# Edge round: window loads (`rel_row`, `win3`, `win`) moved from the Activation queue to the SP queue, two steps ahead, interleaved with the kept-row stores

A Trainium2 kernel in raw Bass, reviewed for correctness before it was run.

## The reference

~~~python
import numpy as np
import jax
import jax.numpy as jnp
def _softmax(x, axis=-1):
    return jax.nn.softmax(x, axis=axis)
def _gelu(x):
    return jax.nn.gelu(x, approximate=True)
def _silu(x):
    return jax.nn.silu(x)
def _sigmoid(x):
    return jax.nn.sigmoid(x)
def _layernorm(x, axis=-1, eps=1e-05):
    m = jnp.mean(x, axis=axis, keepdims=True)
    v = jnp.var(x, axis=axis, keepdims=True)
    return (x - m) / jnp.sqrt(v + eps)
def _scatter_add(tgt, idx, src, axis=0):
    return tgt.at[idx].add(src)
def _segment_sum(src, seg, n):
    return jax.ops.segment_sum(src, seg, n)
kernel_name = 'mk_gnn_preln_d2_gnn_r8_6cdd21'
def setup_inputs(seed: int=0):
    np.random.seed(seed)
    _w = jnp.asarray
    def _rec_inputs():
        import jax
        import jax.numpy as jnp
        _gk = jax.random.key(seed)
        x = -0.000202 + 1 * jax.random.normal(jax.random.fold_in(_gk, 1), (6250, 128), jnp.float32)
        _s = jax.random.randint(jax.random.fold_in(_gk, 2), (100000,), 0, 6250, jnp.int32)
        _d = jax.random.randint(jax.random.fold_in(_gk, 3), (100000,), 0, 6250, jnp.int32)
        _loop = jnp.arange(6250, dtype=jnp.int32)
        src = jnp.concatenate([_s, _d, _loop])
        dst = jnp.concatenate([_d, _s, _loop])
        _o = jnp.argsort(dst, stable=True)
        src = src[_o]
        dst = dst[_o]
        return (x, src, dst)
    x, src, dst = _rec_inputs()
    def _L0_gnn_setup():
        import jax, jax.numpy as jnp
        import numpy as np
        N, D, E, EDIM, HID = (6250, 128, 62500, 64, 128)
        LN_EPS = 1e-05
        def _layernorm(x, g, b):
            m = jnp.mean(x, axis=-1, keepdims=True)
            v = jnp.mean(jnp.square(x - m), axis=-1, keepdims=True)
            return (x - m) * jax.lax.rsqrt(v + LN_EPS) * g + b
        def _gcn(x, W, b, row, col, ew):
            xw = x @ W
            deg = jax.ops.segment_sum(ew, col, num_segments=N) + 1.0
            dinv = jax.lax.rsqrt(deg)
            norm = dinv[row] * ew * dinv[col]
            agg = jax.ops.segment_sum(norm[:, None] * xw[row], col, num_segments=N)
            agg = agg + (dinv * dinv)[:, None] * xw
            return agg + b
        key = jax.random.key(seed)
        ks = jax.random.split(key, 24)
        def lin(k, fi, fo):
            return jax.random.normal(k, (fi, fo), jnp.float32) / np.sqrt(fi)
        return {'x': jax.random.normal(ks[0], (N, D), jnp.float32), 'edge_index': jax.random.randint(ks[1], (2, E), 0, N, jnp.int32), 'W1': lin(ks[2], D, D), 'b1': jnp.zeros((D,), jnp.float32), 'W2': lin(ks[3], D, D), 'b2': jnp.zeros((D,), jnp.float32), 'ln1_g': jnp.ones((D,), jnp.float32), 'ln1_b': jnp.zeros((D,), jnp.float32), 'ln2_g': jnp.ones((D,), jnp.float32), 'ln2_b': jnp.zeros((D,), jnp.float32), 'ei_w1': lin(ks[4], 2 * D, EDIM), 'ei_b1': jnp.zeros((EDIM,), jnp.float32), 'ei_w2': lin(ks[5], EDIM, EDIM), 'ei_b2': jnp.zeros((EDIM,), jnp.float32), 'eu_w1': lin(ks[6], 2 * D + EDIM, HID), 'eu_b1': jnp.zeros((HID,), jnp.float32), 'eu_w2': lin(ks[7], HID, EDIM), 'eu_b2': jnp.zeros((EDIM,), jnp.float32), 'lne_g': jnp.ones((EDIM,), jnp.float32), 'lne_b': jnp.zeros((EDIM,), jnp.float32), 'ew_w': lin(ks[8], EDIM, 1), 'ew_b': jnp.zeros((1,), jnp.float32)}
    _L0_gnn_all = _L0_gnn_setup()
    _L0_gnn_in = {k: v for k, v in _L0_gnn_all.items() if k in ('W1', 'b1', 'W2', 'b2', 'ln1_g', 'ln1_b', 'ln2_g', 'ln2_b', 'ei_w1', 'ei_b1', 'ei_w2', 'ei_b2', 'eu_w1', 'eu_b1', 'eu_w2', 'eu_b2', 'lne_g', 'lne_b', 'ew_w', 'ew_b')}
    del _L0_gnn_all
    def _L1_gnn_setup():
        import jax, jax.numpy as jnp
        import numpy as np
        N_NODES = 6250
        N_EDGES = 75000
        IN_FEATS = 128
        OUT_FEATS = 128
        EPS = 1e-12
        key = jax.random.key(seed)
        k_h, k_w, k_b, k_s, k_d = jax.random.split(key, 5)
        h = jax.random.normal(k_h, (N_NODES, IN_FEATS), dtype=jnp.float32)
        W = jax.random.normal(k_w, (2 * IN_FEATS, OUT_FEATS), dtype=jnp.float32) * 0.05
        b = jax.random.normal(k_b, (OUT_FEATS,), dtype=jnp.float32) * 0.05
        src = jax.random.randint(k_s, (N_EDGES,), 0, N_NODES, dtype=jnp.int32)
        dst = jax.random.randint(k_d, (N_EDGES,), 0, N_NODES, dtype=jnp.int32)
        return {'h': h, 'W': W, 'b': b, 'src': src, 'dst': dst}
    _L1_gnn_all = _L1_gnn_setup()
    _L1_gnn_in = {k: v for k, v in _L1_gnn_all.items() if k in ('W', 'b')}
    del _L1_gnn_all
    return {'x': x, 'src': src, 'dst': dst, 'L0_gnn_W1': _L0_gnn_in['W1'], 'L0_gnn_b1': _L0_gnn_in['b1'], 'L0_gnn_W2': _L0_gnn_in['W2'], 'L0_gnn_b2': _L0_gnn_in['b2'], 'L0_gnn_ln1_g': _L0_gnn_in['ln1_g'], 'L0_gnn_ln1_b': _L0_gnn_in['ln1_b'], 'L0_gnn_ln2_g': _L0_gnn_in['ln2_g'], 'L0_gnn_ln2_b': _L0_gnn_in['ln2_b'], 'L0_gnn_ei_w1': _L0_gnn_in['ei_w1'], 'L0_gnn_ei_b1': _L0_gnn_in['ei_b1'], 'L0_gnn_ei_w2': _L0_gnn_in['ei_w2'], 'L0_gnn_ei_b2': _L0_gnn_in['ei_b2'], 'L0_gnn_eu_w1': _L0_gnn_in['eu_w1'], 'L0_gnn_eu_b1': _L0_gnn_in['eu_b1'], 'L0_gnn_eu_w2': _L0_gnn_in['eu_w2'], 'L0_gnn_eu_b2': _L0_gnn_in['eu_b2'], 'L0_gnn_lne_g': _L0_gnn_in['lne_g'], 'L0_gnn_lne_b': _L0_gnn_in['lne_b'], 'L0_gnn_ew_w': _L0_gnn_in['ew_w'], 'L0_gnn_ew_b': _L0_gnn_in['ew_b'], 'L1_gnn_W': _L1_gnn_in['W'], 'L1_gnn_b': _L1_gnn_in['b']}
def reference(x, src, dst, L0_gnn_W1, L0_gnn_b1, L0_gnn_W2, L0_gnn_b2, L0_gnn_ln1_g, L0_gnn_ln1_b, L0_gnn_ln2_g, L0_gnn_ln2_b, L0_gnn_ei_w1, L0_gnn_ei_b1, L0_gnn_ei_w2, L0_gnn_ei_b2, L0_gnn_eu_w1, L0_gnn_eu_b1, L0_gnn_eu_w2, L0_gnn_eu_b2, L0_gnn_lne_g, L0_gnn_lne_b, L0_gnn_ew_w, L0_gnn_ew_b, L1_gnn_W, L1_gnn_b):
    import jax
    import jax.numpy as jnp
    def _L0_gnn_ref(x, edge_index, W1, b1, W2, b2, ln1_g, ln1_b, ln2_g, ln2_b, ei_w1, ei_b1, ei_w2, ei_b2, eu_w1, eu_b1, eu_w2, eu_b2, lne_g, lne_b, ew_w, ew_b):
        import jax, jax.numpy as jnp
        import numpy as np
        N, D, E, EDIM, HID = (6250, 128, 62500, 64, 128)
        LN_EPS = 1e-05
        def _layernorm(x, g, b):
            m = jnp.mean(x, axis=-1, keepdims=True)
            v = jnp.mean(jnp.square(x - m), axis=-1, keepdims=True)
            return (x - m) * jax.lax.rsqrt(v + LN_EPS) * g + b
        def _gcn(x, W, b, row, col, ew):
            xw = x @ W
            deg = jax.ops.segment_sum(ew, col, num_segments=N) + 1.0
            dinv = jax.lax.rsqrt(deg)
            norm = dinv[row] * ew * dinv[col]
            agg = jax.ops.segment_sum(norm[:, None] * xw[row], col, num_segments=N)
            agg = agg + (dinv * dinv)[:, None] * xw
            return agg + b
        row, col = (edge_index[0], edge_index[1])
        e_in = jnp.concatenate([x[row], x[col]], axis=-1)
        ef = jax.nn.relu(e_in @ ei_w1 + ei_b1) @ ei_w2 + ei_b2
        ew = jax.nn.sigmoid(ef @ ew_w + ew_b)[:, 0]
        out1 = _layernorm(jax.nn.gelu(_gcn(x, W1, b1, row, col, ew), approximate=False), ln1_g, ln1_b)
        cat = jnp.concatenate([out1[row], out1[col], ef], axis=-1)
        ef = _layernorm(ef + (jax.nn.relu(cat @ eu_w1 + eu_b1) @ eu_w2 + eu_b2), lne_g, lne_b)
        ew = jax.nn.sigmoid(ef @ ew_w + ew_b)[:, 0]
        out2 = _layernorm(jax.nn.gelu(_gcn(out1, W2, b2, row, col, ew), approximate=False), ln2_g, ln2_b)
        return out2
    def _L1_gnn_ref(h, W, b, src, dst):
        import jax, jax.numpy as jnp
        import numpy as np
        N_NODES = 6250
        N_EDGES = 75000
        IN_FEATS = 128
        OUT_FEATS = 128
        EPS = 1e-12
        n = h.shape[0]
        msg_sum = jax.ops.segment_sum(h[src], dst, num_segments=n)
        deg = jax.ops.segment_sum(jnp.ones_like(src, dtype=h.dtype), dst, num_segments=n)
        c = msg_sum / jnp.maximum(deg, 1.0)[:, None]
        bundle = jnp.concatenate([h, c], axis=1) @ W + b
        norm = jnp.maximum(jnp.linalg.norm(bundle, axis=1, keepdims=True), EPS)
        return jax.nn.relu(bundle / norm)
    edge_index = jnp.stack([src, dst])
    h = jnp.maximum(_layernorm(x, axis=-1), 0.0)
    x = x + _L0_gnn_ref(h, edge_index, L0_gnn_W1, L0_gnn_b1, L0_gnn_W2, L0_gnn_b2, L0_gnn_ln1_g, L0_gnn_ln1_b, L0_gnn_ln2_g, L0_gnn_ln2_b, L0_gnn_ei_w1, L0_gnn_ei_b1, L0_gnn_ei_w2, L0_gnn_ei_b2, L0_gnn_eu_w1, L0_gnn_eu_b1, L0_gnn_eu_w2, L0_gnn_eu_b2, L0_gnn_lne_g, L0_gnn_lne_b, L0_gnn_ew_w, L0_gnn_ew_b)
    h = jnp.maximum(_layernorm(x, axis=-1), 0.0)
    x = x + _L1_gnn_ref(h, L1_gnn_W, L1_gnn_b, src, dst)
    return x
_drawn_inputs = setup_inputs
def setup_inputs(seed=0):
    import zlib
    import numpy as np
    out = dict(_drawn_inputs(seed))
    spreads = {'L0_gnn_b1': (0.0, 0.1),
     'L0_gnn_b2': (0.0, 0.1),
     'L0_gnn_ln1_g': (1.0, 0.2),
     'L0_gnn_ln1_b': (0.0, 0.1),
     'L0_gnn_ln2_g': (1.0, 0.2),
     'L0_gnn_ln2_b': (0.0, 0.1),
     'L0_gnn_ei_b1': (0.0, 0.8),
     'L0_gnn_ei_b2': (0.0, 0.8),
     'L0_gnn_eu_b1': (0.0, 0.8),
     'L0_gnn_eu_b2': (0.0, 0.8),
     'L0_gnn_lne_g': (1.0, 0.6),
     'L0_gnn_lne_b': (0.0, 0.8)}
    factors = {'L0_gnn_ei_w1': 3.021,
     'L0_gnn_ei_w2': 3.189,
     'L0_gnn_eu_w1': 7.071,
     'L0_gnn_eu_w2': 7.791,
     'L0_gnn_ew_w': 2.731,
     'L1_gnn_b': 8.0}
    for name, (base, spread) in spreads.items():
        noise = np.random.default_rng([zlib.crc32(name.encode()), seed]).standard_normal(out[name].shape)
        drawn = base * np.exp(spread * noise) if base else spread * noise
        out[name] = jnp.asarray(drawn.astype(out[name].dtype))
    for name, factor in factors.items():
        out[name] = (out[name] * factor).astype(out[name].dtype)
    return out
~~~

## The kernel before

This version passed the check below.

Parts that the change does not touch are left out, as marked.

~~~python
import concourse.bass as bass
from concourse import mybir
from contextlib import ExitStack
F32 = mybir.dt.float32
I32 = mybir.dt.int32
BF16 = mybir.dt.bfloat16
F16 = mybir.dt.float16
ALU = mybir.AluOpType
ACT = mybir.ActivationFunctionType
AXX = mybir.AxisListType.X
ds = bass.ds
SP = mybir.EngineType.SP
DVE = mybir.EngineType.DVE
POOL = mybir.EngineType.Pool
ACTE = mybir.EngineType.Activation
def build(nc, x, src, dst, W1, b1, W2, b2, ln1_g, ln1_b, ln2_g, ln2_b, ei_w1, ei_b1, ei_w2, ei_b2,
          eu_w1, eu_b1, eu_w2, eu_b2, lne_g, lne_b, ew_w, ew_b, L1_W, L1_b, out):
    P = 128
    N, D = x.shape
    E = src.shape[0]
    NT = -(-N // P)
    NPAD = NT * P
    FULL = N // NT
    REST = N - FULL * NT
    SUB = 4
    GE = SUB * P
    U = 4
    G = -(-E // (GE * U)) * U
    STEPS = G // U
    EPAD = G * GE
    GP = STEPS
    WIN = 32
    MAXR = N // WIN + 1
    NALL = NPAD + WIN
    SW = 32
    SMAXR = N // SW + 1
    HP = P // 2
    HT = NPAD // HP
    CW = 11
    CGE = 2 * P
    CG = 26
    CB = -(-E // (CGE * CG))
    CMAXR = N // CW + 1
    CT = 25
    CELLS = NT * CW
    CN = CG * CW
    QG = G * GE // CGE
    assert SUB * SW == P and STEPS % 4 == 1 and SUB * HT <= 512
    assert CB * CG <= QG and CB % 2 == 1 and CG % 2 == 0 and CGE <= 256
    ED = ei_w2.shape[0]
    WE = ED + WIN
    TRI = 3 * WIN
    PR = ED + D
    K = G * SUB
    CREDIT = 4
    LN_EPS = 1e-5
# ... lines 57 to 59 left out
    with ctx:
        sb = lambda n, s, d=F32: ctx.enter_context(nc.sbuf_tensor(n, s, d))
        sem = lambda n: ctx.enter_context(nc.semaphore(n))
        dram = lambda n, s, d=F32: nc.dram_tensor(n, s, d, kind="Internal").ap()
# ... lines 64 to 217 left out
        pb = lambda n: ctx.enter_context(nc.psum_tensor(n, [P, 512], F32))
# ... lines 219 to 318 left out
        GROW = U * GE
        FILL = 4
        SLOTS = U * SUB
        NF = SLOTS // FILL
        QS = GROW // CGE
        TB = GE // P
        CHUNKS = [(c * TB, min(TB, NT - c * TB)) for c in range(-(-NT // TB))]
        NC = len(CHUNKS)
        PIECES = [(0, 3 * TB), (3 * TB, 6 * TB), (6 * TB, 9 * TB), (9 * TB, NT)]
        piece_of = lambda t: min(t // (3 * TB), 3)
        LAST_OF = [3, 6, 9, NC]
# ... lines 330 to 335 left out
        ROUND = 1.5 * 2.0 ** 23
# ... lines 337 to 362 left out
        EFULL = (GP - 1) * GROW
        col = lambda v: v.rearrange("(p o) -> p o", o=1)
        wide = lambda v, n: v.rearrange("(o d) -> o d", o=1).broadcast_to([P, n])
        LANES = (112, 120, 124, 126, FULL)
        X_PARTS = [16 * (len(LANES) + (a < REST)) for a, _ in PIECES]
# ... lines 368 to 376 left out
        with nc.Block() as block:
# ... lines 378 to 415 left out
            def _(sp):
# ... lines 417 to 430 left out
                sp.dma_start(tab_q[NPAD:NALL, :, :], zeros[:, 0:3 * ED // 2].bitcast(BF16).rearrange("p (k f) -> p k f", k=3)
                             ).then_inc(s_store, 16)
                sp.dma_start(tab_s[NPAD:NALL, :], zeros[:, 0:D]).then_inc(s_store, 16)
                sp.wait_ge(s_rel, 6 + U)
                sp.dma_start(base_d.rearrange("(p u) -> p u", p=GP), gint[:, 0:U]).then_inc(s_store, 16)
                sp.dma_start(span_d.rearrange("(p u) -> p u", p=GP), gint[:, U:2 * U]).then_inc(s_span, 16)
                sp.dma_start(rel_d.rearrange("(p e) -> p e", p=GP), gdst).then_inc(s_store, 16)
                sp.wait_ge(s_relq, 6 + QS)
                sp.dma_start(cbase_d.rearrange("(p q) -> p q", p=GP), cint[:, 0:QS]).then_inc(s_store, 16)
# ... lines 440 to 571 left out
            def _(dve):
# ... lines 573 to 625 left out
                def biased(c):
                    a, n = CHUNKS[c]
                    dve.wait_ge(s_proj, c + 1)
                    nc.vector.tensor_tensor(big[:, a:a + n, :], pu[c % 2][:, 0:n * P].rearrange("p (t f) -> p t f", f=P),
                                            pq_bias[:, :].unsqueeze(1).broadcast_to([P, n, P]), ALU.add).then_inc(s_tab, 1)
                src_link = chain(dve, s_srcq)
                statistics(0)
# ... lines 633 to 713 left out
        def reset_windows(clear_weights=False, clear_rows=0, clear_bank=None):
            with nc.Block() as block:
# ... lines 716 to 720 left out
                def _(dve):
# ... lines 722 to 725 left out
                    if clear_weights:
                        nc.vector.memset(ew[:, :], 0.0)
                    if clear_bank is not None:
                        nc.vector.memset(clear_bank[0:WIN + 1, 0:U * WIN], 0.0)
                    if clear_rows:
                        nc.vector.memset(acc[0:clear_rows, :], 0.0)
            end_stage()
        def next_windows(dve, link):
# ... lines 734 to 736 left out
            link(nc.vector.tensor_scalar(base_sb[:, 0:G], base_sb[:, 0:G], WIN, NPAD, ALU.add, ALU.min))
        def keep_rows(sp, rows, it, par, k, u, keep):
            sp.wait_ge(s_gat[par][u], 16 * SUB * (k + 1))
            sp.dma_start(kept_d[ds(it * U + u, 1), :, :].rearrange("o p (j d) -> (o p) j d", d=D),
                         rows[:, par, u, :, keep:keep + D]).then_inc(s_keep[par][u], 16)
        def gather_rows(pool, rows, table, width, free):
            def indices_of_two(it, k, half, first, n=2):
                if not first:
                    for s in range(2):
                        for u in range(U):
                            pool.wait_ge(s_gat[s][u], 16 * SUB * (k - 1))
                    pool.nop(nofuse=True)
                nc.gpsimd.tensor_copy(idx[:, 2 * half:2 * half + n, :].rearrange("p s c -> p (s c)"),
                                      idx_all[:, ds(it * U * SUB, n * U * SUB)]).then_inc(s_idx, 1)
                pool.wait_ge(s_idx, k + 1)
                pool.nop(nofuse=True)
            def step(it, par, k, half, first):
                for u in range(U):
                    if not first:
                        pool.wait_ge(free, done((it - 2) * U + u))
                        pool.nop(nofuse=True)
                        pool.wait_ge(s_keep[par][u], 16 * k)
                        pool.nop(nofuse=True)
                    for j in range(SUB):
                        pool.indirect_dma_start(
                            out=rows[:, par, u, j, 0:width], out_offset=None, in_=table,
                            in_offset=bass.IndirectOffsetOnAxis(ap=idx[:, 2 * half + par, u * SUB + j:u * SUB + j + 1], axis=0)
                        ).then_inc(s_gat[par][u], 16)
            def two(it, k, half, first):
                indices_of_two(it, k, half, first)
                step(it, 0, k, half, first)
                step(it + 1, 1, k, half, first)
            two(0, 0, 0, True)
            indices_of_two(2, 1, 1, True)
            step(2, 0, 1, 1, False)
            step(3, 1, 1, 1, False)
            with pool.Fori(0, (STEPS - 5) // 4) as q:
                two(4 * q + 4, 2 * q + 2, 0, False)
                two(4 * q + 6, 2 * q + 3, 1, False)
            indices_of_two(STEPS - 1, STEPS // 2, 0, False, 1)
            step(STEPS - 1, 0, STEPS // 2, 0, False)
        def bases_of(eng, it):
            return nc.values_load_multi_w_load_instructions(
                base_sb[0:1, ds(it * U, U)], engines=(eng,), min_val=0, max_val=NALL - WIN)[1]
        def edge_round(update):
            width = PR if update else ED
            rows = rows_again if update else rows_first
            gtab = tab_pr if update else tab_p
            used = s_u if update else s_t
            LOADED = 48 if update else 32
            LINKS = 8
            with nc.Block() as block:
                @block.sync
                def _(sp):
                    def step(it, par, k):
                        for u in range(U):
                            keep_rows(sp, rows, it, par, k, u, width)
                    if not update:
                        rows_of = lambda d_: d_.rearrange("(p t) f -> p t f", t=NT)
                        sp.dma_start(rows_of(tab_pr)[:, :, 0:ED], big[:, :, 0:ED]).then_inc(s_store, 16)
                    with sp.Fori(0, STEPS // 2) as q:
                        step(2 * q, 0, q)
                        step(2 * q + 1, 1, q)
                    step(STEPS - 1, 0, STEPS // 2)
                    if not update:
                        sp.wait_ge(s_store, 16)
                    for u in range(U):
                        sp.wait_ge(s_keep[0][u], 16 * (STEPS // 2 + 1))
                        sp.wait_ge(s_keep[1][u], 16 * (STEPS // 2))
                @block.gpsimd
                def _(pool):
                    gather_rows(pool, rows, gtab, width + D, used)
                @block.vector
                def _(dve):
                    def hotT_of(it, par, k, u):
                        i = it * U + u
                        dve.wait_ge(s_win[par][u], LOADED * (k + 1))
                        dve.wait_ge(s_t, done(i - 2))
                        nc.vector.tensor_scalar(hot3[:, u % 2, :], rel_row[:, par, u, :],
                                                iota_third[0:TRI, 0:1], None, ALU.is_equal)
                        dve.wait_ge(s_z, done(i - U))
                        nc.vector.tensor_scalar(
                            tT[ED:WE, u, :], rel_rows[ED:WE, par, u, :],
                            iota_col[ED:WE, 0:1], None, ALU.is_equal).then_inc(s_hotT, 1)
                    def take_z(it, par, u):
                        i = it * U + u
                        if update:
                            dve.wait_ge(s_z, done(i))
                            z = pz[u % 2][:, 0:SUB * (ED + 1)].rearrange("p (j f) -> p j f", f=ED + 1)
                            for j in range(SUB):
                                nc.vector.bn_stats(st16[:, u * SUB + j, :], z[:, j, 0:ED])
                            nc.vector.tensor_copy(zw16[:, u * SUB:(u + 1) * SUB], z[:, :, ED]).then_inc(s_zcp, 1)
                        else:
                            dve.wait_ge(s_z, done(i))
                            dve.wait_ge(s_zcp, done(i - 2))
                            q = pz[u % 2][:, 0:SUB * ED].rearrange("p (j f) -> p j f", f=ED)
                            nc.vector.tensor_tensor(te[:, u % 2, :, :], rows[:, par, u, :, 0:ED], q, ALU.add
                                                    ).then_inc(s_t, 1)
                            dve.wait_ge(s_t, done(i))
                            nc.vector.scalar_tensor_tensor(te[:, u % 2, :, :].rearrange("p j f -> p (j f)"),
                                                           te[:, u % 2, :, :].rearrange("p j f -> p (j f)"), 0.0,
                                                           wl4[:, :, :].rearrange("p j f -> p (j f)"),
                                                           ALU.max, ALU.mult).then_inc(s_relu, 1)
# ... lines 840 to 863 left out
                    def hot_of(it):
                        dve.wait_ge(s_sum, done(it - 1))
                        nc.vector.tensor_tensor(
                            hot[:, :, :], iota_row[:, :].unsqueeze(2).broadcast_to([P, WIN, U * SUB]),
                            rel[:, ds(it * U * SUB, U * SUB)].unsqueeze(1).broadcast_to([P, WIN, U * SUB]),
                            ALU.is_equal).then_inc(s_hot, 1)
                    def weigh_hot(it):
                        dve.wait_ge(s_sig, done(it))
                        dve.wait_ge(s_hot, done(it))
                        nc.vector.tensor_tensor(hotd[:, :, :], hot[:, :, :],
                                                wts[:, :].unsqueeze(1).broadcast_to([P, WIN, U * SUB]),
                                                ALU.mult).then_inc(s_hotd, 1)
                    def keep_weights(it):
                        dve.wait_ge(s_sig, done(it))
                        nc.vector.tensor_copy(rawz[:, ds(it * U * SUB, U * SUB)], wts[:, :]).then_inc(s_kept, 1)
                    def add(it, u, first):
                        i = it * U + u
                        dve.wait_ge(s_sum, done(it))
                        dve.wait_ge(s_acc, done(i - 1))
                        sums = 1 if update else WIN + 1
                        a = acc[0:sums, ds(first, WIN)]
                        nc.vector.tensor_tensor(a, a, pd[0][0:sums, u * WIN:(u + 1) * WIN], ALU.add).then_inc(s_acc, 1)
                    def step(it, par, k, behind, last):
                        if behind > 1:
                            keep_weights(it - 2)
                            firsts = bases_of(DVE, it - 2)
                        for u in range(U):
                            if update and not (last and u >= U - 2):
                                if u + 2 < U:
                                    hotT_of(it, par, k, u + 2)
                                else:
                                    hotT_of(it + 1, 1 - par, k + par, u + 2 - U)
                            if behind > 0 and u == U - 1:
                                weigh_hot(it - 1)
                            take_z(it, par, u)
                            if behind > 1 and u < 2:
                                add(it - 2, 2 * u, firsts[2 * u])
                                add(it - 2, 2 * u + 1, firsts[2 * u + 1])
                            if behind > 0 and u == 0:
                                hot_of(it - 1)
                            if behind > 0 and update and u == 1:
                                scale(it - 1)
                        if update:
# ... lines 907 to 916 left out
                    step(1, 1, 0, 1, False)
                    with dve.Fori(0, (STEPS - 3) // 2) as q:
                        step(2 * q + 2, 0, q + 1, 2, False)
                        step(2 * q + 3, 1, q + 1, 2, False)
# ... lines 921 to 923 left out
                    for it in (STEPS - 2, STEPS - 1):
                        keep_weights(it)
                        firsts = bases_of(DVE, it)
                        for u in range(U):
                            add(it, u, firsts[u])
                            if it < STEPS - 1 and u == 0:
                                hot_of(it + 1)
                                weigh_hot(it + 1)
                @block.tensor
                def _(pe):
                    def t_of(it, par, k, u):
# ... lines 935 to 938 left out
                        for j in range(SUB):
                            nc.tensor.matmul(pt[u % 2][0:ED, j * P:(j + 1) * P], rows[:, par, u, j, 0:ED],
                                             ident[:, :], start=(j == 0), stop=False, is_transpose=True,
                                             skip_group_check=True)
                        pe.wait_ge(s_urelu, done(i - 2))
                        for j in range(SUB):
                            nc.tensor.matmul(pu[u % 2][:, j * P:(j + 1) * P], rows[:, par, u, j, ED:PR],
                                             ident[:, :], start=(j == 0), stop=False, is_transpose=True,
                                             skip_group_check=True)
                        pe.wait_ge(s_hotT, done(i))
                        pe.nop(nofuse=True)
                        nc.tensor.matmul(pt[u % 2][0:ED, :], win3[:, par, u, :], hot3[:, u % 2, :],
                                         start=False, stop=True, skip_group_check=True).then_inc(s_t, 1)
                    def u_of(it, par, u):
                        i = it * U + u
                        pe.wait_ge(s_relu, done(i))
                        nc.tensor.matmul(pu[u % 2][:, :], win[0:WE, par, u, :], tT[0:WE, u, :],
                                         start=False, stop=True, skip_group_check=True).then_inc(s_u, 1)
                    def z_of(it, u):
                        i = it * U + u
                        pe.wait_ge(s_urelu if update else s_relu, done(i))
                        pe.wait_ge(s_zcp, done(i - 2))
                        for j in range(SUB):
                            if update:
                                o = pz[u % 2][:, j * (ED + 1):(j + 1) * (ED + 1)]
                                nc.tensor.matmul(o, tT[0:WE, u, j * P:(j + 1) * P], wz[0:WE, :], start=True, stop=False)
                                last = nc.tensor.matmul(o, uT[:, u % 2, j * P:(j + 1) * P], wv[:, :],
                                                        start=False, stop=True)
                            else:
                                last = nc.tensor.matmul(pz[u % 2][:, j:j + 1], tT[:, u, j * P:(j + 1) * P],
                                                        wl[:, :], start=True, stop=True)
                        last.then_inc(s_z, 1)
                    def degrees_of(it):
                        pe.wait_ge(s_hotd, done(it))
                        pe.wait_ge(s_acc, done(it * U - 1))
                        by_tile = lambda v: v.rearrange("p w (u j) -> p j u w", j=SUB)
                        if not update:
                            for j in range(SUB):
                                nc.tensor.matmul(pd[0][WIN:WIN + 1, 0:U * WIN], ones_half[:, :],
# ... lines 978 to 982 left out
                    def q_of(it, par, k, u):
                        i = it * U + u
                        pe.wait_ge(s_hotT, done(i))
                        pe.wait_ge(s_zcp, done(i - 2))
                        pe.wait_ge(s_gat[par][u], 16 * SUB * (k + 1))
                        pe.nop(nofuse=True)
                        for j in range(SUB):
                            last = nc.tensor.matmul(pz[u % 2][:, j * ED:(j + 1) * ED], hotT3[:, u, j * P:(j + 1) * P],
                                                    win3[:, par, u, :], start=True, stop=True)
                        last.then_inc(s_z, 1)
                    def step(it, par, k, first, last):
                        for u in range(U):
                            if not update:
                                q_of(it, par, k, u)
                            elif u < U - 1:
                                t_of(it, par, k, u + 1)
                                z_of(it, u)
                                u_of(it, par, u + 1)
                            elif not last:
                                t_of(it + 1, 1 - par, k + par, 0)
                                z_of(it, u)
                                u_of(it + 1, 1 - par, 0)
                            else:
                                z_of(it, u)
                        if not first:
                            degrees_of(it - 1)
                    for s_ in (s_z, s_sum) + ((s_t, s_u) if update else ()):
                        pe.sem_inc(s_, CREDIT)
                    if update:
                        t_of(0, 0, 0, 0)
                        u_of(0, 0, 0)
                    step(0, 0, 0, True, False)
                    with pe.Fori(0, (STEPS - 3) // 2) as q:
                        step(2 * q + 1, 1, q, False, False)
                        step(2 * q + 2, 0, q + 1, False, False)
                    step(STEPS - 2, 1, STEPS // 2 - 1, False, False)
                    step(STEPS - 1, 0, STEPS // 2, False, True)
                    degrees_of(STEPS - 1)
                @block.scalar
                def _(act):
                    for s_ in (s_sig,) + ((s_relu, s_urelu) if update else (s_hotT, s_sq)):
                        act.sem_inc(s_, CREDIT)
                    def windows_of(it, par, u, firsts):
                        i = it * U + u
                        act.dma_start(rel_row[:, par, u, :],
                                      rel_d[ds(i * GE, GE)].rearrange("(o e) -> o e", o=1)
                                      .broadcast_to([TRI, GE])).then_inc(s_win[par][u], 16)
                        act.dma_start(win3[:, par, u, :], tab_q[ds(firsts[u], WIN), :, :].rearrange("w k f -> (w k) f")
                                      ).then_inc(s_win[par][u], 16)
                        if update:
                            act.dma_start(win[ED:WE, par, u, :], tab_s[ds(firsts[u], WIN), :]).then_inc(s_win[par][u], 16)
                    def first_windows(it, par):
                        firsts = bases_of(ACTE, it)
                        for u in range(U):
                            windows_of(it, par, u, firsts)
                    def hotT_by_distance(it, par, k, u, firsts=None):
                        i = it * U + u
                        apart = uT[0:TRI, u % 2, :]
                        act.wait_ge(s_win[par][u], LOADED * (k + 1))
                        act.wait_ge(s_hotT, done(i - 2))
                        nc.scalar.activation(apart, rel_row[:, par, u, :], ACT.Square, bias=iota_third[0:TRI, 0:1],
                                             scale=-1.0).then_inc(s_sq, 1)
                        act.wait_ge(s_sq, done(i))
                        act.wait_ge(s_z, done(i - U))
                        nc.scalar.activation(hotT3[:, u, :], apart, ACT.Relu,
                                             bias=1.0, scale=-1.0).then_inc(s_hotT, 1)
                        if firsts is not None:
                            windows_of(it + 1, 1 - par, u, firsts)
                    def root_of(it):
                        act.wait_ge(s_dve, it * LINKS + 4)
                        nc.scalar.activation(v16[:, :], v16[:, :], ACT.Sqrt, bias=eps_ln[:, 0:1]).then_inc(s_sqrt, 1)
                    def weights_of(it):
                        if update:
                            act.wait_ge(s_dve, it * LINKS + 8)
                        else:
                            act.wait_ge(s_zcp, done(it * U + U - 1))
                        act.wait_ge(s_kept, done(it - 1))
                        act.wait_ge(s_hotd, done(it - 1))
                        nc.scalar.activation(wts[:, :], zl16[:, :], ACT.Sigmoid, bias=(zb if update else ewl)[:, 0:1],
                                             scale=-1.0 if update else 1.0).then_inc(s_sig, 1)
                    def relus(it, u):
                        i = it * U + u
                        act.wait_ge(s_t, done(i))
                        act.wait_ge(s_z, done(i - 2))
                        nc.scalar.activation(tT[0:ED, u, :], pt[u % 2][0:ED, :], ACT.Relu
                                             ).then_inc(s_relu, 1)
                        act.wait_ge(s_u, done(i))
                        nc.scalar.activation(uT[:, u % 2, :], pu[u % 2][:, :], ACT.Relu,
                                             bias=eub1[:, 0:1]).then_inc(s_urelu, 1)
                    def step(it, par, k, first, left=3):
                        if not update and left > 1:
                            firsts = bases_of(ACTE, it + 1)
                        if not update and left > 2:
                            next_firsts = bases_of(ACTE, it + 2)
                        if update and left > 2:
                            firsts = bases_of(ACTE, it + 2)
                        for u in range(U):
                            if not update and u + 2 < U:
                                hotT_by_distance(it, par, k, u + 2, firsts if left > 1 else None)
                            elif not update and left > 1:
                                hotT_by_distance(it + 1, 1 - par, k + par, u + 2 - U, next_firsts if left > 2 else None)
                            if update:
                                relus(it, u)
                            if update and left > 2:
                                windows_of(it + 2, par, u, firsts)
                            if update and u == 0 and not first:
                                root_of(it - 1)
                            if u == 2 and not first:
                                weights_of(it - 1)
                    act.preload_act_table(ACT.Sigmoid)
                    first_windows(0, 0)
                    if update:
                        first_windows(1, 1)
                    else:
                        firsts = bases_of(ACTE, 1)
                        hotT_by_distance(0, 0, 0, 0, firsts)
                        hotT_by_distance(0, 0, 0, 1, firsts)
                    step(0, 0, 0, True)
                    with act.Fori(0, (STEPS - 3) // 2) as q:
                        step(2 * q + 1, 1, q, False)
                        step(2 * q + 2, 0, q + 1, False)
                    step(STEPS - 2, 1, STEPS // 2 - 1, False, 2)
                    step(STEPS - 1, 0, STEPS // 2, False, 1)
                    if update:
                        root_of(STEPS - 1)
                    weights_of(STEPS - 1)
            end_stage()
            with nc.Block() as block:
                @block.vector
                def _(dve):
                    link = chain(dve, s_dve)
                    link(nc.vector.tensor_scalar(tmpb[:, :], rel[:, :], iota_row[:, 0:1], None, ALU.is_ge))
                    link(nc.vector.scalar_tensor_tensor(tmpb[:, :], rel[:, :], iota_row[:, WIN - 1:WIN], tmpb[:, :],
                                                        ALU.is_le, ALU.mult))
                    link(nc.vector.tensor_tensor(tmpb[:, :], tmpb[:, :], rawz[:, :], ALU.mult))
                    link(nc.vector.tensor_tensor(ew[:, :], ew[:, :], tmpb[:, :], ALU.add))
                    next_windows(dve, link)
            end_stage()
        def sum_kept_round(x_again=False):
            looked = [pt[0], pt[1], pu[0], pu[1]]
            parts_bank, fold_bank = pz, pd
            NS = U * SUB
            PAIRS = U // 2
            SUMS = 2 * U * SUB
            def sums_to(i):
                return SUB * (i + 1) + SUMS
            def looked_to(i):
                return i + 1 + 3 * CREDIT
            def two_by_two(eng, step):
                step(0, 0, 0, 0, STEPS)
                with eng.Fori(0, (STEPS - 3) // 2) as q:
                    step(2 * q + 1, 1, q, 1, STEPS)
                    step(2 * q + 2, 0, q + 1, 1, STEPS)
                step(STEPS - 2, 1, (STEPS - 3) // 2, 1, 2)
                step(STEPS - 1, 0, (STEPS - 1) // 2, 1, 1)
            with nc.Block() as block:
                @block.sync
                def _(sp):
                    def load(it, par):
                        for q in range(PAIRS):
                            sp.wait_ge(s_sq, done(it * PAIRS + q - 2 * PAIRS))
                            for h in range(2):
                                sp.dma_start(srcp_row[h * HP:(h + 1) * HP, par * PAIRS + q, :],
                                             srcp_d[ds((it * U + 2 * q + h) * GE, GE)].rearrange("(o e) -> o e", o=1)
                                             .broadcast_to([HP, GE])).then_inc(s_win[par][q], 16)
                        for u in range(U):
                            i = it * U + u
                            sp.wait_ge(s_sum, sums_to(i - 2 * U))
                            sp.dma_start(rows_kept[:, par, u, :], kept_d[ds(i, 1), :, :].rearrange("o p f -> (o p) f")
                                         ).then_inc(s_gat[par][u], 16)
                    def step(it, par, k, before, left):
                        if left > 1:
                            load(it + 1, 1 - par)
                    load(0, 0)
# ... lines 1157 to 1163 left out
                def _(act):
# ... lines 1165 to 1167 left out
                    def one_hots(it, par, k):
                        for q in range(PAIRS):
                            n = it * PAIRS + q
                            slot = par * PAIRS + q
                            act.wait_ge(s_win[par][q], 32 * (k + 1))
                            act.wait_ge(s_oh, done(n - 1))
                            nc.scalar.activation(dist, srcp_row[:, slot, :], ACT.Square,
# ... lines 1175 to 1183 left out
                    def stage_folded(it, par):
                        act.wait_ge(s_fold, done(it))
                        act.wait_ge(s_acc, done((it - 2) * U + U - 1 + U))
                        nc.scalar.activation(folded[:, par, :], fold_bank[par][:, 0:U * SW], ACT.Copy).then_inc(s_staged, 1)
                    def step(it, par, k, before, left):
                        if before:
                            stage_parts(it - 1, 1 - par)
                        if left > 2:
                            one_hots(it + 2, par, k + 1)
                        if before:
# ... lines 1194 to 1200 left out
                def _(pe):
# ... lines 1202 to 1229 left out
                    def fold_windows(it, par):
# ... lines 1231 to 1235 left out
                        mm.then_inc(s_fold, 1)
                    def step(it, par, k, before, left):
                        if left > 1:
                            look(it + 1, 1 - par)
# ... lines 1240 to 1246 left out
                def _(dve):
# ... lines 1248 to 1266 left out
                    def weigh(it):
                        dve.wait_ge(s_pick, done(it * U + U - 1))
                        nc.vector.tensor_tensor(wr[:, :], wd[:, :], ew[:, ds(it * NS, NS)], ALU.mult).then_inc(s_w, 1)
                    def hot_of(it, par):
                        dve.wait_ge(s_w, done(it))
                        dve.wait_ge(s_hit, done(it))
                        dve.wait_ge(s_sum, sums_to((it - 2) * U + U - 1))
                        nc.vector.tensor_tensor(hotw[:, par, :, :], win_hit,
                                                wr[:, :].unsqueeze(1).broadcast_to([P, SW, NS]),
                                                ALU.mult).then_inc(s_hot, 1)
                    def step(it, par, k, before, left):
                        window_hits(it)
                        for u in range(U):
# ... lines 1280 to 1284 left out
                def _(pool):
                    if x_again:
                        nc.gpsimd.memset(x_sb[96:P, REST:NT, :], 0.0).then_inc(s_pads, 1)
                    pool.sem_inc(s_acc, CREDIT + U)
                    def step(it, par, k, before, left):
                        pool.wait_ge(s_staged, done(it))
                        firsts = bases_of(POOL, it)
# ... lines 1292 to 1423 left out
        HALF = NC // 2
        HALVES = [(0, HALF * TB), (HALF * TB, NT)]
# ... lines 1426 to 1499 left out
        def finish_first():
# ... lines 1501 to 1503 left out
            with nc.Block() as block:
# ... lines 1505 to 1607 left out
                def _(sp):
                    rows_of = lambda d_: d_.rearrange("(p t) f -> p t f", t=NT)
                    for k, (a, b) in enumerate(PIECES):
# ... lines 1611 to 1614 left out
                        sp.dma_start(rows_of(tab_pr)[:, a:b, ED:PR], both[:, a:b, 0:D]).then_inc(s_store, 16)
                        sp.dma_start(rows_of(tab_s[0:NPAD, :])[:, a:b, :], both[:, a:b, D:2 * D]).then_inc(s_store, 16)
                    sp.wait_ge(s_store, 16 * 3 * len(PIECES))
            end_stage()
# ... lines 1619 to 1879 left out
        def transpose_project(source, weight=None, width=D, into=None, add=False, to_acc=False):
            TB = GE // P
            FULLS = NT // TB
# ... lines 1883 to 1887 left out
            with nc.Block() as block:
                @block.tensor
                def _(pe):
# ... lines 1891 to 1900 left out
                    def product(b, par, n):
                        if not to_acc:
                            pe.wait_ge(s_dve, done(b))
                            pe.wait_ge(s_act, done(b - 2))
                            for k in range(n):
                                last = nc.tensor.matmul(pu[par][:, k * P:k * P + width],
                                                        turned[:, par, k * P:(k + 1) * P], weight,
                                                        start=True, stop=True)
                            last.then_inc(s_u, 1)
                    turn(0, 0, TB)
                    with pe.Fori(0, FULLS // 2 - 1) as q:
# ... lines 1912 to 1923 left out
                def _(dve):
                    dve.sem_inc(s_dve, CREDIT)
                    def one(b, par, n):
# ... lines 1927 to 1931 left out
                        else:
                            dve.wait_ge(s_u, done(b - 2))
                            nc.vector.tensor_copy(turned[:, par, 0:n * P], pt[par][:, 0:n * P]).then_inc(s_dve, 1)
                    with dve.Fori(0, FULLS // 2) as q:
# ... lines 1936 to 1940 left out
                def _(act):
# ... lines 1942 to 1949 left out
                    def take(b, par, n):
                        if not to_acc:
                            act.wait_ge(s_u, done(b))
                            act.nop(nofuse=True)
                            nc.scalar.activation(into[:, ds(b * TB, n), 0:width],
                                                 slots(pu[par], n)[:, :, 0:width], ACT.Copy).then_inc(s_act, 1)
                    fetch(0, 0, TB)
                    fetch(1, 1, TB)
# ... lines 1958 to 2025 left out
_INS = ["x", "src", "dst", "L0_gnn_W1", "L0_gnn_b1", "L0_gnn_W2", "L0_gnn_b2", "L0_gnn_ln1_g", "L0_gnn_ln1_b",
# ... lines 2027 to 2029 left out
def kernel(**inputs):
# ... lines 2031 to 2036 left out
    for name in _INS:
        a = _np.ascontiguousarray(inputs[name])
        arrays[f"in_{name}_dram"] = a
        args.append(nc.dram_tensor(f"in_{name}_dram", a.shape, _mybir.dt.from_np(a.dtype), kind="ExternalInput").ap())
    args.append(nc.dram_tensor("out_dram", inputs["x"].shape, _mybir.dt.float32, kind="ExternalOutput").ap())
# ... lines 2042 to 2045 left out
~~~

## The change

The change takes the per-tile window loads off ScalarE, so that its stream holds only activations, and issues them from SP. SP fetches the windows of step `it + 2` as soon as TensorE has finished with those of step `it` in the same slot: `s_u` says so in the update round, `s_z` in the first round. Between these loads it stores the kept rows of step `it + 1`. Both rounds now share one prefetch distance and one prologue that loads the windows of steps 0 and 1.

~~~diff
--- before.py
+++ after.py
@@ -782,23 +782,48 @@
             width = PR if update else ED
             rows = rows_again if update else rows_first
             gtab = tab_pr if update else tab_p
             used = s_u if update else s_t
+            window_used = s_u if update else s_z
             LOADED = 48 if update else 32
             LINKS = 8
             with nc.Block() as block:
                 @block.sync
                 def _(sp):
-                    def step(it, par, k):
+                    def windows_of(it, par, u, firsts):
+                        i = it * U + u
+                        sp.dma_start(rel_row[:, par, u, :],
+                                     rel_d[ds(i * GE, GE)].rearrange("(o e) -> o e", o=1)
+                                     .broadcast_to([TRI, GE])).then_inc(s_win[par][u], 16)
+                        sp.dma_start(win3[:, par, u, :], tab_q[ds(firsts[u], WIN), :, :].rearrange("w k f -> (w k) f")
+                                     ).then_inc(s_win[par][u], 16)
+                        if update:
+                            sp.dma_start(win[ED:WE, par, u, :], tab_s[ds(firsts[u], WIN), :]).then_inc(s_win[par][u], 16)
+                    def first_windows(it, par):
+                        firsts = bases_of(SP, it)
                         for u in range(U):
-                            keep_rows(sp, rows, it, par, k, u, width)
+                            windows_of(it, par, u, firsts)
+                    def step(it, par, k, left=3):
+                        if left > 2:
+                            firsts = bases_of(SP, it + 2)
+                        for u in range(U):
+                            if left > 2:
+                                sp.wait_ge(window_used, done(it * U + u))
+                                windows_of(it + 2, par, u, firsts)
+                            if left > 1:
+                                keep_rows(sp, rows, it + 1, 1 - par, k + par, u, width)
+                    first_windows(0, 0)
+                    first_windows(1, 1)
                     if not update:
                         rows_of = lambda d_: d_.rearrange("(p t) f -> p t f", t=NT)
                         sp.dma_start(rows_of(tab_pr)[:, :, 0:ED], big[:, :, 0:ED]).then_inc(s_store, 16)
-                    with sp.Fori(0, STEPS // 2) as q:
+                    for u in range(U):
+                        keep_rows(sp, rows, 0, 0, 0, u, width)
+                    with sp.Fori(0, (STEPS - 3) // 2) as q:
                         step(2 * q, 0, q)
                         step(2 * q + 1, 1, q)
-                    step(STEPS - 1, 0, STEPS // 2)
+                    step(STEPS - 3, 0, (STEPS - 3) // 2)
+                    step(STEPS - 2, 1, (STEPS - 3) // 2, 2)
                     if not update:
                         sp.wait_ge(s_store, 16)
                     for u in range(U):
                         sp.wait_ge(s_keep[0][u], 16 * (STEPS // 2 + 1))
@@ -1021,22 +1046,9 @@
                 @block.scalar
                 def _(act):
                     for s_ in (s_sig,) + ((s_relu, s_urelu) if update else (s_hotT, s_sq)):
                         act.sem_inc(s_, CREDIT)
-                    def windows_of(it, par, u, firsts):
-                        i = it * U + u
-                        act.dma_start(rel_row[:, par, u, :],
-                                      rel_d[ds(i * GE, GE)].rearrange("(o e) -> o e", o=1)
-                                      .broadcast_to([TRI, GE])).then_inc(s_win[par][u], 16)
-                        act.dma_start(win3[:, par, u, :], tab_q[ds(firsts[u], WIN), :, :].rearrange("w k f -> (w k) f")
-                                      ).then_inc(s_win[par][u], 16)
-                        if update:
-                            act.dma_start(win[ED:WE, par, u, :], tab_s[ds(firsts[u], WIN), :]).then_inc(s_win[par][u], 16)
-                    def first_windows(it, par):
-                        firsts = bases_of(ACTE, it)
-                        for u in range(U):
-                            windows_of(it, par, u, firsts)
-                    def hotT_by_distance(it, par, k, u, firsts=None):
+                    def hotT_by_distance(it, par, k, u):
                         i = it * U + u
                         apart = uT[0:TRI, u % 2, :]
                         act.wait_ge(s_win[par][u], LOADED * (k + 1))
                         act.wait_ge(s_hotT, done(i - 2))
@@ -1045,10 +1057,8 @@
                         act.wait_ge(s_sq, done(i))
                         act.wait_ge(s_z, done(i - U))
                         nc.scalar.activation(hotT3[:, u, :], apart, ACT.Relu,
                                              bias=1.0, scale=-1.0).then_inc(s_hotT, 1)
-                        if firsts is not None:
-                            windows_of(it + 1, 1 - par, u, firsts)
                     def root_of(it):
                         act.wait_ge(s_dve, it * LINKS + 4)
                         nc.scalar.activation(v16[:, :], v16[:, :], ACT.Sqrt, bias=eps_ln[:, 0:1]).then_inc(s_sqrt, 1)
                     def weights_of(it):
@@ -1069,35 +1079,23 @@
                         act.wait_ge(s_u, done(i))
                         nc.scalar.activation(uT[:, u % 2, :], pu[u % 2][:, :], ACT.Relu,
                                              bias=eub1[:, 0:1]).then_inc(s_urelu, 1)
                     def step(it, par, k, first, left=3):
-                        if not update and left > 1:
-                            firsts = bases_of(ACTE, it + 1)
-                        if not update and left > 2:
-                            next_firsts = bases_of(ACTE, it + 2)
-                        if update and left > 2:
-                            firsts = bases_of(ACTE, it + 2)
                         for u in range(U):
                             if not update and u + 2 < U:
-                                hotT_by_distance(it, par, k, u + 2, firsts if left > 1 else None)
+                                hotT_by_distance(it, par, k, u + 2)
                             elif not update and left > 1:
-                                hotT_by_distance(it + 1, 1 - par, k + par, u + 2 - U, next_firsts if left > 2 else None)
+                                hotT_by_distance(it + 1, 1 - par, k + par, u + 2 - U)
                             if update:
                                 relus(it, u)
-                            if update and left > 2:
-                                windows_of(it + 2, par, u, firsts)
                             if update and u == 0 and not first:
                                 root_of(it - 1)
                             if u == 2 and not first:
                                 weights_of(it - 1)
                     act.preload_act_table(ACT.Sigmoid)
-                    first_windows(0, 0)
-                    if update:
-                        first_windows(1, 1)
-                    else:
-                        firsts = bases_of(ACTE, 1)
-                        hotT_by_distance(0, 0, 0, 0, firsts)
-                        hotT_by_distance(0, 0, 0, 1, firsts)
+                    if not update:
+                        hotT_by_distance(0, 0, 0, 0)
+                        hotT_by_distance(0, 0, 0, 1)
                     step(0, 0, 0, True)
                     with act.Fori(0, (STEPS - 3) // 2) as q:
                         step(2 * q + 1, 1, q, False)
                         step(2 * q + 2, 0, q + 1, False)
~~~

## The check

The check is the build for the chip, then a run in the instruction-level simulator with its race detector on. The run must end, and the outputs must be finite and agree with the reference within bounds. The ways it can end:

A. it passes
B. a data race: two accesses to the same memory (SBUF, PSUM or DRAM) that nothing orders, a PSUM bank conflict among them
C. a semaphore race: a wait that different increments can meet, or an increment or clear that is not ordered with a wait and can change what the wait sees
D. deadlock or hang: instructions wait on each other for ever, whether the build finds the cycle, the simulator stops, or the run times out
E. NaN or inf turns up in an output or on the way
F. wrong values: finite, but they differ from the reference by more than the check allows
G. a read of memory that was never written or still holds another tile's data, or an access out of bounds
H. the build refuses the kernel: no space, an operand or instruction that the hardware rules do not allow, or a check of the builder such as low-precision accumulation
I. the chip stops the program with an error

## The review, before the run

Sizes used below: E = 206250, so G = 404, STEPS = 101 and `(STEPS - 3) // 2` = 49. `done(i)` is not shown. Its uses beside `sem_inc(s_, CREDIT)` fit i + 1 + 4.

**Window slots used again while in flight (highest risk).** Slot `[par, u]` is rewritten for `it + 2` after `sp.wait_ge(window_used, done(it * U + u))`.

- Update round, `s_u`: DVE `hotT_of` reads `rel_row` and `rel_rows`, then raises `s_hotT`. `t_of` waits on `s_hotT`, reads `win3` and raises `s_t`. The ScalarE relu waits on `s_t` and raises `s_relu`. `u_of` waits on `s_relu`, reads `win` and raises `s_u`. So `s_u` at `done(i)` covers every reader. The old code waited on the same value in `relus` just before its loads.
- First round, `s_z`: the Square activation reads `rel_row` and raises `s_sq`. The Relu activation waits for it and raises `s_hotT`. `q_of` waits for that, reads `win3`, and its last matmul raises `s_z`. Matmuls complete in program order (the Trainium skill, "TensorE: Matmul & The Clock Gate"), so the last one covers all four. `hotT_of` runs only `if update`, so no DVE read of the window slot is visible in this round.

**Load semaphores.** `s_win[par][u]` takes 32 or 48 per trip, and readers wait for `LOADED * (k + 1)`. The loads may finish in any order, so only the full count is meaningful (the Trainium skill, "DMA: Bandwidth & Descriptors"). The next trip's loads are issued only after a signal that descends from that very wait, so increments of two trips cannot mix.

**Trip counts on SP.**

- The loop gives `it` = 0..97, followed by `step(98, 0, 49)` and `step(99, 1, 49, 2)`.
- Windows: steps 0 and 1 in the prologue, then 2..100. Each is loaded once.
- Kept rows: step 0 in the prologue, then 1..100 through `keep_rows(sp, rows, it + 1, 1 - par, k + par, ...)`. Even `it` = 2q gives parity 1 with k = q. Odd `it` = 2q+1 gives parity 0 with k = q + 1.
- The last store waits for `s_gat[0][u]` at 64 · 51, and parity 0 has 51 gathers.
- The final waits are 16 · 51 and 16 · 50, which match 51 even and 50 odd steps.

**Deadlock; the place that deserves the least trust.** SP now blocks on both PE progress and gathers in one stream.

- At step `it` it waits for use of window (it, u), issues (it+2, u), then waits for gather (it+1, u).
- That gather needs `free` from it−1 and `s_keep` from it−1. SP issued that store at step it−2.
- Use of window `it` needs loads issued at step it−2 and rows gathered for `it`. Those need the store of it−2, issued at step it−3.
- PE's `degrees_of(it - 1)` depends on weights from ScalarE. That engine may stop in `hotT_by_distance(it + 1, ...)`, whose window was issued at SP step it−1.
- Pool's index refill waits only for earlier gathers. Every edge points backwards.
- Start: windows 0 and 1 need no release, and the gathers for steps 0 and 1 need no store.

**ScalarE after the removal.** All uses of `windows_of`, `first_windows` and `firsts` are gone. The first-round prologue still computes one-hots 0 and 1, and the `left > 1` guard still stops after tile (100, 3).

**First reads on SP.** `base_sb`, `rel_d`, `tab_q` and `tab_s` were read by ScalarE at the same point of the same block, so the preceding stage must already order them. Nothing in the visible block writes them. The `tab_pr` store touches a different table.

**Registers and build.** SP holds four bases per step, where ScalarE held up to eight. `bases_of` already serves several engines. SP already issues register-addressed DMAs with register-valued waits, in `keep_rows` and in `load` of `sum_kept_round`. None of the moved loads visibly casts, and both queues are hardware-generated. Register pressure on SP elsewhere in the kernel is not visible and remains a small doubt.

**Numerics, bounds.** Values, layouts, slices and the arithmetic are unchanged. The largest tile index is 403, inside `rel_d`. `bases_of` keeps its bound of `NALL - WIN`.

Chances: A 0.88, B 0.03, C 0.02, D 0.03, E 0.005, F 0.01, G 0.01, H 0.01, I 0.005.

Forecast: A

## The result

The version passed the check. It also gave the right result on a Trainium2 chip.

## Which parts matter

Each of these was run through the same check:

- the change without its part at lines 1025 to 1038 (from `def windows_of(it, par, u, firsts):`) of the kernel before: passed the check

## Why

The change moves window loads to another queue and leaves the data, layouts and arithmetic alone. It holds because each window slot keeps a release signal that comes after its last reader.

**Window slots, update round.** SP issues the loads for step `it + 2` after `sp.wait_ge(window_used, done(it * U + u))`, here on `s_u`.
- The readers of a slot form a chain. `hotT_of` reads the distances and raises `s_hotT`.
- `t_of` waits for that and reads `win3` in its closing matmul, which raises `s_t`.
- The relu waits for `s_t`, and `u_of` waits for `s_relu`. `u_of` reads `win` and raises `s_u`.

Had the wait been on `s_t`, the load of `win[ED:WE, par, u, :]` could have overlapped `u_of`, which starts only after `s_t`. That slip was not run.

**Window slots, first round.** The signal is `s_z`. The Square reads `rel_row`, the Relu raises `s_hotT`, and `q_of` reads `win3` and signals with `last.then_inc(s_z, 1)`. A release on `s_hotT` would have let the `win3` load run against the matmuls (not run).

The old code had the same releases. In the update round, `relus` waited for `s_u` before the loads. In the first round, `act.wait_ge(s_z, done(i - U))` stood before the loads of `it + 1`, and tile `i - U` is the earlier user of that slot.

**Load counts.** Each trip adds 32 or 48 to `s_win[par][u]`, and the visible readers wait for `LOADED * (k + 1)`, the whole sum. The next trip's loads start only after a signal that descends from that wait.

**Kept rows.** The call is `keep_rows(sp, rows, it + 1, 1 - par, k + par, u, width)`. At `it = 1` with q = 0 it stores step 2, parity 0, and needs `s_gat` at 16 · 4 · 2 = 128. With plain `k` the wait would be 64, which step 0's gather already meets, so the store could read `rows` during step 2's gather (not run).

**Trips.** With STEPS = 101 the loop runs 49 times and covers `it` = 0 to 97. The two calls after it cover 98 and 99. Windows are loaded for steps 0 to 100 and rows stored for 0 to 100, once each. One trip more would have asked for the windows of step 101, past the last of the 404 tiles (not run).

**Deadlock.** In SP's order, step `it` waits for use of window `it`, issues the loads of `it + 2`, then waits for the gather of `it + 1`.
- That gather comes later in Pool's order than step `it`'s. It waits for `free` and `s_keep` of step `it - 1`, and SP issued that store at its step `it - 2`.
- Use of window `it` needs loads that SP issued at step `it - 2`.
- DVE's `hotT_of(it + 1, ...)` needs loads that SP issued at step `it - 1`.

No visible wait points at something SP issues later.

**The run with a part left out.** It kept lines 1025 to 1038: the old ScalarE `windows_of` and `first_windows`, which nothing calls once the rest of the change is in, and the parameter `firsts=None` of `hotT_by_distance`, which is then unused. It emits the same instructions, so its pass says only that removing them was tidying.

**Not settled.** No run of the changed kernel varied the release signal, the prefetch distance or the store index. `done`, the opening lines of `t_of` and parts of the DVE stream are left out, so those links rest on the pass. No timing is shown.

## On a chip

The Trainium skill, in "DMA: Bandwidth & Descriptors", says that a transfer's pieces finish independently and only the full semaphore count means the data has landed, so one simulated order of completions does not show every order a chip can take. The code waits for the full 32 or 48 per trip, and this version gave the right result on a Trainium2 chip. How often or under what load it ran there is not shown.

## The review in hindsight

The forecast was right. The deciding step was the tracing of each window slot to its last reader: "So `s_u` at `done(i)` covers every reader", and, for the first round, that `q_of`'s last matmul raises `s_z` after every read of `win3`. The trip count closed the other half: windows and stores for steps 0 to 100, with final waits of 16 · 51 and 16 · 50.

The deadlock part was thinner than its conclusion. "Every edge points backwards" rests on SP, Pool, PE's `degrees_of` and ScalarE's first-round stop, but it does not follow DVE's `hotT_of(it + 1, 1 - par, k + par, u + 2 - U)`, which in the update round also waits on `s_win` one step ahead. That edge points backwards too, since SP issues those loads at step `it - 1`.

The review also named the old release only for the update round. The first round had one as well, `act.wait_ge(s_z, done(i - U))`, which would have shown directly that the slot rule was kept. The doubt about register pressure on SP was closed by the build.

## What to carry to other kernels

When loads move to another engine's queue, the old engine's program order may have been part of what released the buffer. List every reader of the slot and check that the new queue waits on a signal raised after the last of them has completed, separately for each variant of the round.
Then walk the new queue in order and show that no wait depends, directly or through the other engines, on something this queue issues later, and count first and last trips against the semaphore totals with the real step number.
